# A change to a kernel

A Trainium2 kernel in Tile. Each change is traced through the code before it is run; then its result is given, and at the end why.

## The kernel

This version passes the check below. Parts that the changes do not touch are left out, as marked.

~~~python
from contextlib import ExitStack
import concourse.bass as bass
import concourse.tile as tile
from concourse import mybir
from concourse.masks import make_identity
from concourse._compat import with_exitstack
F32 = mybir.dt.float32
BF = mybir.dt.bfloat16
I32 = mybir.dt.int32
AF = mybir.ActivationFunctionType
ALU = mybir.AluOpType
AX = mybir.AxisListType
PSUM = bass.MemoryType.PSUM
DRAM = bass.MemoryType.DRAM
# ... lines 15 to 34 left out
):
    nc = tc.nc
    P = 128
    N, D = x.shape
    E, A = edge_attr.shape
    L, R = weights.shape[:2]
    NT = (N + P - 1) // P
    NP = NT * P
    K = R * NP
    HI = K // P
    NLAST = N - (NT - 1) * P
    EP, ET = split_edges(E)
    S = P - 1
    T = 4 * ((E // S + 1 + 3) // 4)
    ROWS = T * S + 1
    A1 = A + 1
    W = A + 3
    PAD = float(K + 1)
    DC = D // P
    NB = (R + 1) * DC
    const = ctx.enter_context(tc.tile_pool(name="const", bufs=1))
    dram = ctx.enter_context(tc.tile_pool(name="dram", bufs=1, space=DRAM))
    table = dram.tile([ROWS, W], F32, name="table")
# ... lines 58 to 61 left out
        tc.declare_no_dep(ins.ins, group=group, reason=reason)
        tc.add_to_no_dep_group(group, ins.ins)
    def after_all(ins, earlier):
        for e in earlier:
            tc.add_manual_dep(ins.ins, e.ins.name, mybir.DependencyInfo(
                mybir.DependencyClass.Sync, mybir.DependencyReason.DATA))
    ident = const.tile([P, P], F32, name="ident")
# ... lines 69 to 80 left out
    before = const.tile([P, P], F32, name="before")
    nc.vector.tensor_scalar(before, rel, 0.0, None, op0=ALU.is_gt)
    after = const.tile([P, P], F32, name="after")
    nc.vector.tensor_scalar(after, rel, 0.0, None, op0=ALU.is_lt)
    shift = const.tile([P, P], F32, name="shift")
    nc.vector.tensor_scalar(shift, rel, 1.0, None, op0=ALU.is_equal)
    ones = const.tile([P, P], F32, name="ones")
# ... lines 88 to 90 left out
    ew_sb = const.tile([A1, D], F32, name="ew_sb")
# ... lines 92 to 100 left out
    src_i = const.tile([P, T], I32, name="src_i")
    seg = const.tile([P, T], F32, name="seg")
    row_i = const.tile([P, T], I32, name="row_i")
    GA = 8
    with tc.tile_pool(name="keys", bufs=1) as keys, tc.tile_pool(name="hot", bufs=3) as hot, \
            tc.tile_pool(name="hist", bufs=1, space=PSUM) as hist_p:
# ... lines 107 to 109 left out
        flat = sums.rearrange("(p a) d -> p (a d)", p=P)
# ... lines 111 to 134 left out
        nc.vector.scalar_tensor_tensor(hi, typ_i, float(NT), hi_i, op0=ALU.mult, op1=ALU.add)
        meta = keys.tile([EP, ET, 3], F32, name="meta")
        nc.vector.memset(meta[:, :, 0], 1.0)
        key = keys.tile([EP, ET], F32, name="key")
        nc.vector.scalar_tensor_tensor(key, typ_i, float(NP), dst_i, op0=ALU.mult, op1=ALU.add)
# ... lines 140 to 155 left out
        for t0 in range(0, ET, GA):
# ... lines 157 to 170 left out
        cur, nxt, step = run_a, run_b, 1
# ... lines 172 to 176 left out
        nc.tensor.matmul(first_p, before, count, start=True, stop=False)
        nc.tensor.matmul(first_p, ones, cur, start=False, stop=True)
        first = keys.tile([P, HI], F32, name="first")
        nc.vector.tensor_copy(first, first_p)
        used_p = hist_p.tile([P, HI], F32, name="used_p")
        nc.tensor.matmul(used_p, ident, first, start=True, stop=False, skip_group_check=True)
# ... lines 183 to 185 left out
        with tc.tile_pool(name="rank", bufs=3) as rank, \
                tc.tile_pool(name="rank_p", bufs=2, space=PSUM) as rank_p:
# ... lines 188 to 204 left out
                    same = rank.tile([EP, 4, P], BF, name="same")
# ... lines 206 to 223 left out
                        mine = rank.tile([EP, 2, HI], F32, name="mine")
# ... lines 225 to 235 left out
    with tc.tile_pool(name="prep1", bufs=1) as prep1, tc.tile_pool(name="prep", bufs=3) as prep, \
            tc.tile_pool(name="prep_p", bufs=2, space=PSUM) as prep_p:
        key1 = prep1.tile([P, T], F32, name="key1")
        for t0 in range(0, T, GA):
# ... lines 240 to 246 left out
            turned = prep.tile([A1, GA, P], F32, name="turned")
# ... lines 248 to 270 left out
        done = prep1.tile([P, 1], F32, name="done")
        nc.vector.tensor_scalar(done, row_f, 0.0, None, op0=ALU.is_gt)
# ... lines 273 to 292 left out
    edge = ctx.enter_context(tc.tile_pool(name="edge", bufs=3))
    wpool = ctx.enter_context(tc.tile_pool(name="wpool", bufs=1))
    node = ctx.enter_context(tc.tile_pool(name="node", bufs=1))
    eps = const.tile([P, 1], F32, name="eps")
    nc.vector.memset(eps, EPS)
    def edge_phase(l, x_rows, readers):
        with tc.tile_pool(name=f"edge_p{l}", bufs=3, space=PSUM) as edge_p:
            last, puts = None, []
            for t0 in range(0, T, 2):
                if t0 % GA == 0:
                    g = min(GA, T - t0)
                    at = edge.tile([A1, GA, P], F32, name="at", bufs=2)
                    nc.sync.dma_start(at[:, :g, :].rearrange("a g p -> a (g p)"),
                                      attr_t[:, t0 * P:(t0 + g) * P])
                xs = edge.tile([P, 2, D], F32, name="xs", bufs=2)
# ... lines 308 to 331 left out
                for i in range(2):
                    put = nc.gpsimd.indirect_dma_start(
                        out=sums[:, :],
                        out_offset=bass.IndirectOffsetOnAxis(ap=row_i[:, t0 + i:t0 + i + 1], axis=0),
# ... lines 336 to 345 left out
    def node_phase(l, w_sb, x_in, x_out, puts):
        loads = []
        rows = sums.rearrange("(r c p) d -> c p r d", r=R, p=P)
        with tc.tile_pool(name=f"node_p{l}", bufs=2, space=PSUM) as node_p:
            for c in range(NT):
# ... lines 351 to 364 left out
                o_p = node_p.tile([P, D], F32, name="o_p")
# ... lines 366 to 387 left out
    readers = zeroed
    for l in range(L):
        w_sb = load_weights(l)
        puts = edge_phase(l, x if l == 0 else x_mid[l - 1], readers)
# ... lines 392 to 398 stand in the diff
    E = src.shape[0]
    L, R = weights.shape[:2]
    NT = (N + P - 1) // P
    T = (E + P - 1) // P
    T -= T % -2
    U = T // 2
    assert OCT * A == P
# ... lines 406 to 413 stand in the diff
            reach.append((ASIDE + lo, ASIDE + hi))
        elif lo // RING == hi // RING:
            reach.append((lo % RING, hi % RING))
        else:
            reach.append((0, RING - 1))
    ident, ones, iota_w = consts
# ... lines 420 to 434 stand in the diff
        row = bias_s.tile([P, 1], F32, name="row")
        nc.vector.tensor_copy(row, node_i)
        is_row = bias_s.tile([P, PARTS], F32, name="is_row")
        part = bias_s.tile([P, D], BF, name="part")
        rows_of = bias_s.tile([P, D], F32, name="rows_of")
# ... lines 440 to 447 left out
    x_all = big.tile([P, NT, D], F32, name="x_all")
    acc = big.tile([P, DC + 1, R, ASIDE + 2 * P + WIN], F32, name="acc")
# ... lines 450 to 454 left out
    full_ones = big.tile([P, P], BF, name="full_ones")
# ... lines 456 to 463 left out
    for rows_of in x_mid:
        nc.scalar.dma_start(rows_of[N - P:N, :], x_all[:, NT - 1, :])
    src_r = big.tile(list(src_i.shape), I32, name="src_r")
    src_e = big.tile([P, 2 * FIRST], I32, name="src_e")
    came = big.tile([P, 2 * FIRST, P], F32, name="came")
    came_i = came.bitcast(I32)
    edge = ctx.enter_context(tc.tile_pool(name="edge", bufs=2))
    rows = ctx.enter_context(tc.tile_pool(name="rows", bufs=ROWS))
# ... lines 472 to 488 stand in the diff
            nc.scalar.dma_start(x_all[:, c0:c0 + n, :], x[c0 * P:(c0 + n) * P, :].rearrange("(c p) d -> p c d", p=P))
        if c0 + 6 >= NT - 1:
            last = N - (NT - 1) * P
            nc.scalar.dma_start(x_all[:last, NT - 1, :], x[N - last:, :])
    def load_root(l):
        r_sb = wpool.tile([P, DC, D], F32, name="r_sb")
        nc.sync.dma_start(r_sb, roots[l].rearrange("(c p) e -> p c e", p=P))
        b_sb = wpool.tile([P, D], F32, name="b_sb")
# ... lines 497 to 505 stand in the diff
            nc.vector.tensor_scalar(to, of, float(P), float(there), op0=ALU.is_lt, op1=ALU.mult)
            nc.vector.scalar_tensor_tensor(to, of, float(-P), to, op0=ALU.add, op1=ALU.add)
    def find_came():
        e = 2 * P * order[0]
        nc.scalar.dma_start(came_i.rearrange("p t e -> p (t e)"),
                            src[e:e + 2 * FIRST * P][None, :].to_broadcast([P, 2 * FIRST * P]))
        for t in range(2 * FIRST):
            nc.vector.tensor_scalar(came[:, t, :], came_i[:, t, :], node_i[:, 0:1], None, op0=ALU.is_equal)
    def layer(l, r_sb, b_sb, ats, early, pools):
# ... lines 515 to 522 stand in the diff
        w_sb = wpool.tile([P, R * DC, D], F32, name="w_sb")
        CH = DC + 1 if l == 0 else DC
# ... lines 525 to 561 stand in the diff
                nc.tensor.matmul(ew_ps[q][:, k].rearrange("p i d -> p (i d)"), full_ones[:PARTS, :],
                                 bias.rearrange("p i d -> p (i d)"), start=True, stop=False)
            for k in range(n):
                half = slice(k * 2 * A, (k + 1) * 2 * A)
                nc.tensor.matmul(ew_ps[q][:, k].rearrange("p i d -> p (i d)"), at[half, :],
                                 ew_sb[half].rearrange("p i d -> p (i d)"), start=False, stop=True,
                                 skip_group_check=done + k >= OCT)
        def gather_early(p):
            u = order[p]
            if first_of(p, 2):
                early_next[u // 2] = room(rows, D)
            gather_pair(nc, early_next[u // 2], x_mid[l][:N, :], src_e, u, order[0])
        def complete(q):
            for k in pairs_of(q):
                rest = (r_pool if k else o_pool).tile([P, 2, D], F32, name="r_p" if k else "o_p")
# ... lines 577 to 580 left out
        def weigh(q, pairs=None):
            pairs = pairs_of(q) if pairs is None else pairs
            there = xs[q][:, pairs.start:pairs.stop]
            nc.vector.tensor_mul(there, ew_ps[q][:, pairs.start:pairs.stop], there)
            nc.scalar.activation(there, there, AF.Relu)
        def weigh_last(q, k):
            for i in range(2):
                there = xs[q][:, k, i, :]
                nc.vector.tensor_mul(there, ew_ps[q][:, k, i, :], there)
                nc.scalar.activation(there, there, AF.Relu)
        def one_hot(q):
# ... lines 592 to 601 stand in the diff
            bank, part = banks[span]
            first = opens(u) and part == 0
            if first:
                h_bank[bank] = h_pool.tile([P, 4 * P], F32, name="h_p")
# ... lines 606 to 615 stand in the diff
                                         start=False, stop=(i == 1 and closes(u)), skip_group_check=True)
                return
# ... lines 618 to 624 stand in the diff
            n = D + 1 if l == 0 else D
            h_ss[span] = edge.tile([P, D + 1], F32, name="h_s", bufs=4)
            nc.scalar.activation(h_ss[span][:WK, :n], h_ps[span][:WK, :n], AF.Copy)
        def turn(span):
            for d in range(DC):
                nc.tensor.transpose(h_ps[span][:, d * WK:(d + 1) * WK], h_ss[span][:WK, d * P:(d + 1) * P], ident[:WK, :WK])
            if l == 0:
                nc.tensor.matmul(h_ps[span][:, DC * WK:(DC + 1) * WK], h_ss[span][:WK, D:D + 1].to_broadcast([WK, P]),
# ... lines 633 to 638 stand in the diff
                    place_i[0:1, u0:min(u0 + 8, U)], engines=[mybir.EngineType.DVE], min_val=0,
                    max_val=ASIDE + 2 * P - 1, skip_runtime_bounds_check_because="it is a place in acc")
                places[:] = [u // 8, *loaded]
            place = nc.s_assert_within(places[1 + u % 8], *reach[u],
                                       skip_runtime_bounds_check_because="it is a place in acc")
            there = acc[:, :CH, :, bass.ds(place, WIN)]
            nc.vector.tensor_tensor(there, h_ps[span][:, :CH * WK].rearrange("p (c r w) -> p c r w", c=CH, r=R), there, op=ALU.add)
        def root_turn(c):
            rs[c] = r_pool.tile([P, 2, DC * P], F32, name="r_p")
            for d in range(DC):
                nc.tensor.transpose(rs[c][:, 0, d * P:(d + 1) * P], x_all[:, c, d * P:(d + 1) * P], ident)
        def root_turned(c):
            t_ss[c] = edge.tile([P, DC, P], F32, name="t_s", bufs=1)
            nc.scalar.activation(t_ss[c], rs[c][:, 0, :], AF.Copy)
        def root_mul(c):
            for d in range(DC):
# ... lines 655 to 662 stand in the diff
            n = min(P, N - c * P)
            slot = slot_of(c)
            o_p = o_ps[c, part] = (r_pool if part == 1 and c < 2 else o_pool).tile(
                [P, 2, D], F32, name="r_p" if part == 1 and c < 2 else "o_p")
            for j, r in enumerate(parts_of(c)[part]):
                for d in range(DC):
                    nc.tensor.matmul(o_p[:n, j, :], acc[:, d, r, slot:slot + n], w_sb[:, r * DC + d, :],
                                     start=(d == 0), stop=(d == DC - 1))
            if l == 0 and part == 0:
                for r in range(R):
                    nc.tensor.transpose(o_p[:n, 1, r:r + 1], acc[0:1, DC, r, slot:slot + n], ident[0:1, 0:1])
        def slot_of(c):
            return c % (RING // P) * P if c > 1 else ASIDE + c * P
        def move():
            there = acc[:, :CH, :, ASIDE + P:ASIDE + 2 * P]
# ... lines 678 to 686 left out
        def node_end(c, part):
            n = min(P, N - c * P)
            o_p = o_ps[c, part]
# ... lines 690 to 716 left out
        def load_x0(c):
            n = min(P, N - c * P)
            x0s[c] = edge.tile([P, D], F32, name="x0", bufs=2)
            if n < P:
                nc.vector.memset(x0s[c], 0.0)
            nc.sync.dma_start(x0s[c][:n, :], x[c * P:c * P + n, :])
        node_at = {s: c for c, s in enumerate(starts)}
        turns_of = [node_at[s] for s in sorted(node_at)]
# ... lines 725 to 763 stand in the diff
                if l > 0 and it + 3 < FIRST:
                    complete(pair(3) // 2)
                if pair(3) // 2 != order[-1] // 2:
                    weigh(pair(3) // 2)
            if pair(3) is not None and pair(3) // 2 == order[-1] // 2:
                k = pair(3) % 2
                if pair(3) == order[-1]:
                    weigh_last(pair(3) // 2, k)
                else:
                    weigh(pair(3) // 2, range(k, k + 1))
            if l == 0 and pair(4) is not None and first_of(it + 4, 2):
# ... lines 775 to 780 stand in the diff
                root_turn(root_at[it])
            if it - 2 in root_at:
                root_turned(root_at[it - 2])
            if it - 3 in root_at:
# ... lines 785 to 810 left out
            if pair(3) is not None and first_of(it + 3, 2) and pair(3) // 2 == order[-1] // 2:
                one_hot(pair(3) // 2)
            for span in add_at.get(it, ()):
                add(span)
# ... lines 815 to 821 stand in the diff
GAP = 8
RING = 1024
ASIDE = RING + WIN
ROOTS = 24
GROUP = 8
ROWS = 8
OCT = 4
# ... lines 829 to 844 stand in the diff
            v += 1
# ... lines 846 to 866 stand in the diff
    groups, n = [], 0
    while n < len(spans):
        m = n + 1
        while m < min(n + share, len(spans)) and closes[m] - closes[m - 1] <= 4:
            m += 1
        groups.append(range(n, m))
        n = m
# ... lines 874 to 916 stand in the diff
            assert p <= moved or least[u] >= 2 * P
            assert all(p < starts[c] or least[u] >= P * c for c in range(8, NT, 8))
# ... lines 919 to 934 stand in the diff
    nc = tc.nc
    P = 128
    N, D = x.shape
    E = src.shape[0]
    NT = (N + P - 1) // P
    TC = src_laid.shape[1]
    T = (E + P - 1) // P
# ... lines 942 to 948 stand in the diff
    ones = keep.tile([1, P], F32, name="ones_o")
    nc.vector.memset(ones, 1.0)
    iota_w = keep.tile([P, WK // WIN, WIN + GAP], F32, name="iota_w")
    nc.gpsimd.iota(iota_w, pattern=[[WIN, WK // WIN], [1, WIN + GAP]], base=0, channel_multiplier=0,
                   allow_small_or_imprecise_dtypes=True)
    node_i = keep.tile([P, 1], F32, name="node_i")
    nc.gpsimd.iota(node_i, pattern=[[0, 1]], base=0, channel_multiplier=1, allow_small_or_imprecise_dtypes=True)
    src_i = keep.tile([P, TC], I32, name="src_io")
    seg = keep.tile([P, TC], F32, name="seg_o")
    src_f = keep.tile([P, 2 * FIRST], I32, name="src_f")
    place_i = keep.tile([1, U], I32, name="place_i")
    flag = keep.tile([1, 1], I32, name="flag")
    x_root = keep.tile([P, ROOTS, D], F32, name="x_root")
    with tc.tile_pool(name="look", bufs=1) as look, tc.tile_pool(name="look_p", bufs=2, space=PSUM) as look_p, \
# ... lines 963 to 972 left out
        ends = look.tile([P, 4], F32, name="ends")
        nc.vector.memset(ends, 0.0)
        base_i = look.tile([1, U + 1], I32, name="base_i")
        nc.vector.memset(base_i, 0)
# ... lines 977 to 983 stand in the diff
            gather_pair(nc, first_rows[u // 2], x, src_f, u, K)
        dst_t = look.tile([P, TC], F32, name="dst_t")
        nc.vector.tensor_copy(dst_t, dst_raw)
        base = look.tile([1, U], F32, name="base")
# ... lines 988 to 994 stand in the diff
        nc.tensor.matmul(base_p[:, :U], ones, base_g, start=True, stop=True)
        nc.vector.tensor_sub(limits[:, 0, :], limits[:, 0, :], base)
        nc.vector.scalar_tensor_tensor(limits[:, 1, :], base, 0.01, limits[:, 1, :], op0=ALU.add, op1=ALU.subtract)
        astray = look.tile([1, 1], F32, name="astray")
# ... lines 999 to 1003 left out
        tiles, last = divmod(E, P)
        nc.vector.tensor_reduce(ends[:, 0:1], off[:, :tiles], AX.X, ALU.max)
        nc.vector.tensor_reduce(ends[:, 2:3], off[:, :tiles], AX.X, ALU.min)
        if last:
            nc.vector.tensor_copy(ends[:last, 3:4], off[:last, tiles:tiles + 1])
            nc.vector.tensor_copy(ends[:last, 1:2], ends[:last, 3:4])
            nc.vector.tensor_tensor(ends[:last, 2:3], ends[:last, 2:3], ends[:last, 3:4], op=ALU.min)
        beyond = look.tile([P, 1], F32, name="beyond")
# ... lines 1012 to 1017 stand in the diff
        nc.vector.tensor_reduce(worst, beyond_p, AX.X, ALU.max)
        nc.vector.tensor_tensor(worst, worst, astray, op=ALU.max)
        nc.vector.tensor_scalar(flag, worst, 0.0, None, op0=ALU.is_gt)
# ... lines 1021 to 1027 left out
        nc.vector.tensor_scalar(ring[:, :K], base_g[:, :K], float(ASIDE), None, op0=ALU.add)
        nc.vector.tensor_copy(place_i, ring[:, :U])
        nc.vector.scalar_tensor_tensor(seg[:, :2 * U], typ_t[:, :2 * U], float(WIN), off[:, :2 * U],
                                       op0=ALU.mult, op1=ALU.add)
# ... lines 1032 to 1039 stand in the diff
def laid_out(inputs):
    import numpy as _np
    P = 128
    attr = _np.asarray(inputs["edge_attr_32"])
    E, A = attr.shape
    U = -(-E // (2 * P))
    G = -(-U // GROUP)
    rows = _np.zeros((G * GROUP * 2 * P, A), attr.dtype)
# ... lines 1048 to 1055 left out
def kernel(**inputs):
# ... lines 1057 to 1063 left out
    for name in _INS:
        a = _np.ascontiguousarray(inputs[name])
        arrays[f"in_{name}_dram"] = a
        args.append(nc.dram_tensor(f"in_{name}_dram", a.shape, _mybir.dt.from_np(a.dtype),
                                   kind="ExternalInput").ap())
    for name, a in laid_out(inputs).items():
        arrays[f"in_{name}_dram"] = a
        args.append(nc.dram_tensor(f"in_{name}_dram", a.shape, _mybir.dt.from_np(a.dtype),
                                   kind="ExternalInput").ap())
    shape = tuple(inputs["x"].shape)
    args.append(nc.dram_tensor("out_0_dram", shape, _mybir.dt.float32, kind="ExternalOutput").ap())
# ... lines 1075 to 1078 left out
~~~

## The check

Each version is built for the chip and then run in the instruction-level simulator with its race detector on. The run must end, and the outputs must be finite and agree with the reference within bounds. A version can fail by a data race, a semaphore race, a deadlock, NaN or inf, wrong values, a read of memory that it has not written, or a refusal by the build. The simulator fills memory that was never written with NaN and refuses most reads of bytes that still belong to an earlier tile. Tile gives a tile its slot at its first write; tiles of one tag take their slots in the order in which the code first writes them, while other ready work may be reordered; a deadlock over slots is found when the kernel is built.

## Change 1, to the kernel above

~~~diff
--- before.py
+++ after.py
@@ -392,7 +392,7 @@
         readers = node_phase(l, w_sb, x0 if l == 0 else x_sb, x_mid[l] if l < L - 1 else None, puts)
 @with_exitstack
 def ordered_path(ctx, tc, x, attr_laid, A, weights, roots, biases, edge_w, edge_b, out, src, src_i, seg, place_i, consts, x_root,
-                 first_rows, node_i):
+                 first_rows, node_i, flag, keep):
     nc = tc.nc
     P = 128
     N, D = x.shape
@@ -406,8 +406,10 @@
     DC = D // P
     WK = R * WIN
     AHEAD = 9
-    order, _, _, least, most = schedule(N, E, 1)
-    span_of = {u: s for s in spans_of(N, E) for u in range(*s)}
+    Z = zone_of(N, E)
+    ZU = first_zone(N, E)
+    slots = 2 * (ZU + 2 * -(-NT // 2) - ZU) * P
+    order, _, _, least, most = schedule(N, E, 1, 0)
     reach = []
     for u, (lo, hi) in enumerate(zip(least, most)):
         if u < order[0]:
@@ -420,15 +422,18 @@
     dram = ctx.enter_context(tc.tile_pool(name="dram_o", bufs=1, space=DRAM))
     x_mid = [dram.tile([N + P, D], F32, name=f"x_mid{l}") for l in range(L - 1)]
     ew_all = [dram.tile([P, 4 * D], F32, name=f"ew_all{q}") for q in range(-(-U // 2))]
+    table = dram.tile([slots, D + 2], F32, name="zone_table")
     big = ctx.enter_context(tc.tile_pool(name="big", bufs=1))
-    ew_sb = big.tile([P, 2, D], F32, name="ew_sb")
+    only = ExitStack()
+    early_pool = only.enter_context(tc.tile_pool(name="first", bufs=1, side="right"))
+    ew_sb = early_pool.tile([P, 2, D], F32, name="ew_sb")
     nc.vector.memset(ew_sb, 0.0)
     for j in range(OCT):
         nc.scalar.dma_start(ew_sb[j * A:(j + 1) * A, j % 2, :], edge_w)
-    seed = big.tile([P, 2, D], F32, name="seed")
+    seed = early_pool.tile([P, 2, D], F32, name="seed")
     for i in range(2):
         nc.scalar.dma_start(seed[:, i, :], edge_b[None, :].to_broadcast([P, D]))
-    bias = big.tile([PARTS, 2, D], BF, name="bias")
+    bias = early_pool.tile([PARTS, 2, D], BF, name="bias")
     with tc.tile_pool(name="bias_s", bufs=1) as bias_s:
         left = bias_s.tile([P, D], F32, name="left")
         nc.scalar.dma_start(left, edge_b[None, :].to_broadcast([P, D]))
@@ -472,17 +477,6 @@
     wpool = ctx.enter_context(tc.tile_pool(name="wpool", bufs=1))
     o_pool = ctx.enter_context(tc.tile_pool(name="o_p", bufs=1, space=PSUM))
     r_pool = ctx.enter_context(tc.tile_pool(name="r_p", bufs=1, space=PSUM))
-    at_groups = list(dict.fromkeys(u // GROUP for u in order))
-    def first_of(p, n):
-        return p == 0 or order[p - 1] // n != order[p] // n
-    def last_of(p, n):
-        return p == U - 1 or order[p + 1] // n != order[p] // n
-    def opens(u):
-        p = order.index(u)
-        return p == 0 or span_of[order[p - 1]] != span_of[u]
-    def closes(u):
-        p = order.index(u)
-        return p == U - 1 or span_of[order[p + 1]] != span_of[u]
     def load_x(c0):
         n = min(6, NT - 1 - c0)
         if n > 0:
@@ -497,9 +491,80 @@
         nc.sync.dma_start(b_sb, biases[l:l + 1, :].to_broadcast([P, D]))
         return r_sb, b_sb
     def load_at(g):
-        at = edge.tile([P, GROUP // 2, P], F32, name="at", bufs=2)
+        at = early_pool.tile([P, GROUP // 2, P], F32, name="at", bufs=2)
         nc.sync.dma_start(at.rearrange("p q e -> p (q e)"), attr_laid[g])
         return at
+    zt = 2 * Z
+    meta = early_pool.tile([P, zt, 2], F32, name="meta")
+    slot_i = early_pool.tile([P, zt], I32, name="slot_i")
+    slot_f = early_pool.tile([P, zt], F32, name="slot_f")
+    rank = early_pool.tile([P, zt], F32, name="rank")
+    before = early_pool.tile([P, P], BF, name="before")
+    total = early_pool.tile([P, 5, WK], BF, name="total")
+    blank = early_pool.tile([P, D + 2], F32, name="blank")
+    half_i = keep.tile([P, 1], F32, name="half_i")
+    hots = {}
+    def sort_begin():
+        mine = src_i[:, :zt]
+        nc.vector.tensor_scalar(slot_i, mine, 8, 2, op0=ALU.arith_shift_right, op1=ALU.logical_shift_left)
+        nc.vector.tensor_copy(slot_f, slot_i)
+        nc.vector.tensor_scalar(slot_i, mine, 6, 1, op0=ALU.arith_shift_right, op1=ALU.bitwise_and)
+        nc.vector.scalar_tensor_tensor(slot_f, slot_i, 2.0, slot_f, op0=ALU.mult, op1=ALU.add)
+        nc.vector.tensor_scalar(slot_i, mine, 7, 1, op0=ALU.arith_shift_right, op1=ALU.bitwise_and)
+        nc.vector.scalar_tensor_tensor(slot_f, slot_i, 1.0, slot_f, op0=ALU.mult, op1=ALU.add)
+        nc.vector.tensor_scalar(slot_i, mine, P // 2 - 1, None, op0=ALU.bitwise_and)
+        nc.vector.tensor_copy(meta[:, :, 0], seg[:, :zt])
+        nc.vector.tensor_copy(meta[:, :, 1], slot_i)
+        nc.vector.tensor_scalar(half_i, node_i, float(P // 2), float(-(P // 2)), op0=ALU.is_ge, op1=ALU.mult)
+        nc.vector.tensor_add(half_i, half_i, node_i)
+        nc.vector.tensor_scalar(before[:, :WK], iota_w[:, :, :WIN], node_i, None, op0=ALU.is_gt)
+        nc.vector.tensor_scalar(before[:, WK:], iota_w[:, R - 1, WIN:WIN + P - WK], node_i, None, op0=ALU.is_gt)
+        nc.vector.memset(blank[:, :D + 1], -1.0)
+        nc.vector.memset(blank[:, D + 1:], float(P))
+    def sort_clear(j, n):
+        t0, t1 = slots // P * j // n, slots // P * (j + 1) // n
+        nc.sync.dma_start(table[t0 * P:t1 * P, :].rearrange("(t p) w -> p t w", p=P),
+                          blank[:, None, :].to_broadcast([P, t1 - t0, D + 2]))
+    def sort_hot(g):
+        hots[g] = early_pool.tile([P, 4, WK], BF, name="sort_hot", bufs=2)
+        for i in range(4):
+            t = 4 * g + i
+            nc.vector.tensor_scalar(hots[g][:, i, :], iota_w[:, :, :WIN], slot_f[:, t:t + 1], None, op0=ALU.is_equal)
+            if t == 0:
+                nc.vector.memset(total[:, 0, :], 0.0)
+            elif i == 0:
+                nc.vector.tensor_copy(total[:, 0, :], total[:, 4, :])
+            nc.vector.tensor_add(total[:, i + 1, :], total[:, i, :], hots[g][:, i, :])
+    def sort_count(g):
+        seat = o_pool.tile([P, 2, D], F32, name="o_p")
+        flat = seat.rearrange("p a d -> p (a d)")[:, :4 * WK]
+        nc.tensor.matmul(flat, before, hots[g].rearrange("p t w -> p (t w)"), start=True, stop=False)
+        nc.tensor.matmul(flat, full_ones, total[:, :4].rearrange("p t w -> p (t w)"), start=False, stop=True)
+        nc.vector.tensor_mul(hots[g], flat.rearrange("p (t w) -> p t w", w=WK), hots[g])
+        nc.vector.tensor_reduce(rank[:, 4 * g:4 * g + 4], hots[g], AX.X, ALU.add)
+    def sort_end():
+        most_p = o_pool.tile([P, 2, D], F32, name="o_p")
+        crowd = early_pool.tile([P, 2], F32, name="crowd")
+        nc.vector.tensor_reduce(crowd[:, 0:1], rank, AX.X, ALU.max)
+        nc.vector.tensor_scalar(rank, rank, float(P - 1), None, op0=ALU.min)
+        nc.vector.scalar_tensor_tensor(slot_f, slot_f, float(P), rank, op0=ALU.mult, op1=ALU.add)
+        nc.vector.tensor_copy(slot_i, slot_f)
+        nc.tensor.transpose(most_p[:1, 0, :P], crowd[:, 0:1], ident)
+        nc.vector.tensor_reduce(crowd[:1, 1:2], most_p[:1, 0, :P], AX.X, ALU.max)
+        nc.vector.tensor_scalar(flag, crowd[:1, 1:2], P - 0.5, None, op0=ALU.is_gt)
+    def sort_step(it):
+        n = zt // 4
+        at, odd = divmod(it - SORT_AT, SORT_EVERY)
+        if it == SORT_AT - 4:
+            sort_begin()
+        if 0 <= it - SORT_AT < 10:
+            sort_clear(it - SORT_AT, 10)
+        if odd == 0 and 0 <= at < n:
+            sort_hot(at)
+        if odd == 1 and 0 <= at < n:
+            sort_count(at)
+        if it == SORT_AT + SORT_EVERY * n:
+            sort_end()
     def find_rows():
         mine = src_i[:, 2 * order[0]:2 * (order[0] + FIRST)]
         for to, of, there in ((src_r, src_i, N + P), (src_e, mine, N)):
@@ -515,8 +580,10 @@
         h_pool = pools.enter_context(tc.tile_pool(name="h_p", bufs=2, space=PSUM))
         ew_pool = pools.enter_context(tc.tile_pool(name="ew_p", bufs=OCT // 2, space=PSUM))
         share = 2 if l > 0 else 1
-        _, starts, moved, _, _ = schedule(N, E, share)
-        taken, turns, added, banks = stages(N, E, share)
+        order, starts, moved, _, _ = schedule(N, E, share, l)
+        steps = len(order)
+        taken, turns, added, banks = stages(N, E, share, l)
+        span_of = {u: s for s in spans_in(N, E, l) for u in range(*s)}
         by_step = lambda steps: {p: [s for s in steps if steps[s] == p] for p in set(steps.values())}
         take_at, turn_at, add_at = by_step(taken), by_step(turns), by_step(added)
         x_rows = x if l == 0 else x_mid[l - 1]
@@ -525,37 +592,91 @@
         xs, ew_ps, ohs, h_ps, h_ss, o_ps, rs = {}, {}, {}, {}, {}, {}, {}
         x0s, mvs, oh_bs, t_ss, places = {}, {}, {}, {}, []
         r_next, ats_next, early_next = (None, None), {}, {}
-        seen, h_bank, ew_ss = [0], {}, {}
+        seen, h_bank, ew_ss, zone, hot, waiting = [0], {}, {}, {}, {}, []
+        def first_of(p, n):
+            return p == 0 or order[p - 1] // n != order[p] // n
+        def opens(u):
+            p = order.index(u)
+            return p == 0 or span_of[order[p - 1]] != span_of[u]
+        def closes(u):
+            p = order.index(u)
+            return p == steps - 1 or span_of[order[p + 1]] != span_of[u]
         def gather(u):
+            if u >= ZU:
+                return
             p = order.index(u)
             if p < FIRST:
                 xs[u // 2] = early[u // 2]
             else:
                 if first_of(p, 2):
                     xs[u // 2] = room(rows, D)
-                gather_pair(nc, xs[u // 2], x_rows, src_i if l == 0 else src_r, u)
+                gather_pair(nc, xs[u // 2], x_rows, src_i if l == 0 else src_r, u, after=scatter)
+        def scatter():
+            if waiting:
+                there, q, k, i = waiting.pop(0)
+                t = 4 * q + 2 * k + i
+                put = nc.gpsimd.indirect_dma_start(
+                    out=table[:, :], out_offset=bass.IndirectOffsetOnAxis(ap=slot_i[:, t:t + 1], axis=0),
+                    in_=there[:, k, i, :], in_offset=None)
+                tc.declare_no_dep(put.ins, group="zone", reason="each edge has a row of its own")
+                tc.add_to_no_dep_group("zone", put.ins)
         def pairs_of(q):
-            return range(min(2, U - 2 * q))
+            return range(2 if 2 * q >= ZU else min(2, U - 2 * q))
+        def rows_of(u, i):
+            return xs[u // 2][:, u % 2, i, :]
         def load_ew(q):
+            if 2 * q >= ZU:
+                there = zone[q] = late_pool.tile([P, 2, 2, D + 2], F32, name="zone", bufs=2)
+                xs[q] = there[:, :, :, :D]
+                t = 4 * (q - ZU // 2)
+                nc.sync.dma_start(there.rearrange("p k i w -> p (k i) w"),
+                                  table[t * P:(t + 4) * P, :].rearrange("(t p) w -> p t w", p=P))
+                return
             n = len(pairs_of(q))
-            ew_ss[q] = edge.tile([P, 2, 2, D], F32, name="ew_s", bufs=3)
+            ew_ss[q] = late_pool.tile([P, 2, 2, D], F32, name="ew_s", bufs=3)
             nc.sync.dma_start(ew_ss[q][:, :n].rearrange("p k i d -> p (k i d)"), ew_all[q][:, :n * 2 * D])
         def keep_ew(q):
             n = len(pairs_of(q))
-            ew_s = edge.tile([P, 2, 2, D], F32, name="ew_s", bufs=3)
+            if 2 * q < Z:
+                there = early_pool.tile([P, 2, 2, D + 2], F32, name="keep", bufs=KEEP)
+                nc.scalar.activation(there[:, :, :, :D], ew_ps[q], AF.Copy)
+                nc.vector.tensor_copy(there[:, :, :, D:], meta[:, 4 * q:4 * q + 4, :].rearrange("p (k i) w -> p k i w", k=2))
+                waiting.extend((there, q, k, i) for k in range(2) for i in range(2))
+                return
+            ew_s = early_pool.tile([P, 2, 2, D + 2], F32, name="keep", bufs=KEEP).rearrange("p k i w -> p (k i w)")
+            ew_s = ew_s[:, :4 * D].rearrange("p (k i d) -> p k i d", k=2, i=2)
             nc.scalar.activation(ew_s[:, :n], ew_ps[q][:, :n], AF.Copy)
             nc.sync.dma_start(ew_all[q][:, :n * 2 * D], ew_s[:, :n].rearrange("p k i d -> p (k i d)"))
         def seed_ew(q):
             n = len(pairs_of(q))
             ew_ps[q] = ew_pool.tile([P, 2, 2, D], F32, name="ew_p")
+            if 2 * q >= ZU:
+                for k in range(2):
+                    half = slice(k * (P // 2), (k + 1) * (P // 2))
+                    for i in range(2):
+                        nc.tensor.matmul(ew_ps[q][half, 0, 0, i * P:(i + 1) * P],
+                                         zone[q][:, k, i, D + 1:D + 2].to_broadcast([P, P // 2]), ident,
+                                         start=(i == 0), stop=(i == 1), skip_group_check=True)
+                return
             if l > 0:
                 nc.scalar.activation(ew_ps[q][:, :n], ew_ss[q][:, :n], AF.Copy)
                 return
             if len(ew_ps) > OCT // 2:
                 nc.scalar.activation(ew_ps[q][:, :n], seed[:, None, :, :].to_broadcast([P, n, 2, D]), AF.Copy)
+        def choose(q):
+            hot[q] = late_pool.tile([P, 2, P], F32, name="hot", bufs=2)
+            nc.vector.tensor_scalar(hot[q].rearrange("p i e -> p (i e)"), ew_ps[q][:, 0, 0, :], half_i, None,
+                                    op0=ALU.is_equal)
+        def expand(q):
+            c = 2 * (q - ZU // 2)
+            for k in range(2):
+                half = slice(k * (P // 2), (k + 1) * (P // 2))
+                for i in range(2):
+                    nc.tensor.matmul(ew_ps[q][:, k, i, :], hot[q][half, i, :], x_all[half, min(c + i, NT - 1), :],
+                                     start=(i == 0), stop=(i == 1), skip_group_check=True)
         def make_ew(q):
             n = len(pairs_of(q))
-            at = ats[2 * q // GROUP][:, q % (GROUP // 2), :]
+            at = ats[2 * q // GROUP, 2 * q < Z][:, q % (GROUP // 2), :]
             done = seen[0]
             seen[0] += n
             for k in range(max(0, min(n, OCT - done))):
@@ -592,10 +713,10 @@
             ohs[q] = edge.tile([P, 4, WK], F32, name="oh", bufs=3)
             n = 2 * len(pairs_of(q))
             for i in reversed(range(n)):
-                nc.vector.tensor_scalar(ohs[q][:, i, :], iota_w[:, :, :WIN], seg[:, 4 * q + i:4 * q + i + 1], None,
-                                        op0=ALU.is_equal)
+                at = zone[q][:, i // 2, i % 2, D:D + 1] if q in zone else seg[:, 4 * q + i:4 * q + i + 1]
+                nc.vector.tensor_scalar(ohs[q][:, i, :], iota_w[:, :, :WIN], at, None, op0=ALU.is_equal)
             if l == 0:
-                oh_bs[q] = edge.tile([P, 4, WK], BF, name="oh_b", bufs=3)
+                oh_bs[q] = early_pool.tile([P, 4, WK], BF, name="oh_b", bufs=3)
                 nc.scalar.activation(oh_bs[q][:, :n], ohs[q][:, :n], AF.Copy)
         def reduce(u):
             span = span_of[u]
@@ -606,10 +727,10 @@
             if opens(u):
                 h_ps[span] = h_bank[bank][:, part * D:] if share > 1 else h_bank[bank]
             h_p = h_ps[span]
-            if turned(span):
+            if turned(span, Z):
                 for i in range(2):
                     t = u % 2 * 2 + i
-                    nc.tensor.matmul(h_p[:WK, :D], ohs[u // 2][:, t, :], xs[u // 2][:, u % 2, i, :],
+                    nc.tensor.matmul(h_p[:WK, :D], ohs[u // 2][:, t, :], rows_of(u, i),
                                      start=(i == 0 and first), stop=(i == 1 and closes(u)), skip_group_check=True)
                     if l == 0:
                         nc.tensor.matmul(h_p[:WK, D:D + 1], oh_bs[u // 2][:, t, :], full_ones[:, 0:1],
@@ -618,7 +739,7 @@
             for i in range(2):
                 for d in range(CH):
                     nc.tensor.matmul(h_p[:, d * WK:(d + 1) * WK],
-                                     xs[u // 2][:, u % 2, i, d * P:(d + 1) * P] if d < DC else full_ones,
+                                     rows_of(u, i)[:, d * P:(d + 1) * P] if d < DC else full_ones,
                                      (ohs if d < DC else oh_bs)[u // 2][:, u % 2 * 2 + i, :],
                                      start=(i == 0 and d == 0 and first), stop=(i == 1 and closes(u)), skip_group_check=True)
         def take(span):
@@ -633,6 +754,10 @@
                                  ident[:WK, :WK], start=True, stop=True)
         def add(span):
             u = span[0]
+            if u < Z or u >= ZU:
+                there = acc[:, :CH, :, ASIDE:ASIDE + WIN]
+                nc.vector.tensor_tensor(there, h_ps[span][:, :CH * WK].rearrange("p (c r w) -> p c r w", c=CH, r=R), there, op=ALU.add)
+                return
             if places[:1] != [u // 8]:
                 u0 = u // 8 * 8
                 _, loaded = nc.values_load_multi_w_load_instructions(
@@ -655,8 +780,6 @@
                 nc.tensor.matmul(rs[c][:, 1, :], t_ss[c][:, d, :], r_sb[:, d, :], start=(d == 0), stop=(d == DC - 1))
         def root_keep(c):
             nc.vector.tensor_add(x_root[:, at_root[c], :], rs[c][:, 1, :], b_sb)
-            if l == L - 1:
-                nc.vector.tensor_add(x_all[:, c, :], x_all[:, c, :], x0s[c])
         def parts_of(c):
             return ((0,), (1, 2)) if c else ((0,), (1,), (2,))
         def node_mul(c, part):
@@ -725,39 +848,51 @@
         at_root = {c: (j + 2 * FIRST) % ROOTS for j, c in enumerate(turns_of)}
         root_at = {}
         for j, c in enumerate(turns_of):
-            step = max(3 + int((U - 110) * (1 - (1 - j / NT) ** 0.5)), max(root_at, default=-1) + 6)
+            step = max(3 + int((steps - 110) * (1 - (1 - j / NT) ** 0.5)), max(root_at, default=-1) + 6)
             if j >= ROOTS:
                 step = max(step, starts[turns_of[j - ROOTS]] + 5)
             assert step + 8 <= starts[c]
             root_at[step] = c
+        if l > 0:
+            for p, u in enumerate(order):
+                if u >= ZU:
+                    assert all(p - 5 < starts[c] for c in (u - ZU, u - ZU + 1 - 2 * (u % 2)) if 0 < c < NT)
         for it in range(-11, max(starts) + 8):
             def pair(k):
-                return order[it + k] if 0 <= it + k < U else None
+                return order[it + k] if 0 <= it + k < steps else None
             if pair(AHEAD) is not None:
                 gather(pair(AHEAD))
-            if l < L - 1 and 0 <= it + AHEAD - U < FIRST:
-                gather_early(it + AHEAD - U)
+            if l < L - 1 and 0 <= it + SOON - steps < FIRST:
+                gather_early(it + SOON - steps)
             if l == 0 and it == 20:
                 find_came()
                 find_rows()
             if l > 0 and pair(LOAD_EW) is not None and first_of(it + LOAD_EW, 2):
                 load_ew(pair(LOAD_EW) // 2)
-            if l == 0 and pair(AHEAD) is not None and pair(AHEAD) // GROUP not in ats:
-                ats[pair(AHEAD) // GROUP] = load_at(pair(AHEAD) // GROUP)
+            if l == 0 and pair(AHEAD) is not None and (pair(AHEAD) // GROUP, pair(AHEAD) < Z) not in ats:
+                ats[pair(AHEAD) // GROUP, pair(AHEAD) < Z] = load_at(pair(AHEAD) // GROUP)
+            if l == 0:
+                sort_step(it)
             if l == 0 and it >= -4 and (it + 4) % 20 == 0 and (it + 4) // 20 * 6 < NT - 1:
                 load_x((it + 4) // 20 * 6)
             if it == 10:
                 nc.sync.dma_start(w_sb, weights[l].rearrange("r (c p) e -> p (r c) e", p=P))
-            if l == L - 1 and it + 2 in root_at:
-                load_x0(root_at[it + 2])
-            if l < L - 1 and it == U - 10:
+            if l == L - 1 and it + 3 in node_at:
+                load_x0(node_at[it + 3])
+            if l == L - 1 and it in node_at:
+                c = node_at[it]
+                nc.vector.tensor_add(x_all[:, c, :], x_all[:, c, :], x0s[c])
+            if l < L - 1 and it == steps - 10:
                 r_next = load_root(l + 1)
             if pair(0) is not None:
                 reduce(pair(0))
             for span in take_at.get(it, ()):
                 take(span)
-            if l == 0 and pair(5) is not None and first_of(it + 5, 2):
-                make_ew(pair(5) // 2)
+            if pair(5) is not None and first_of(it + 5, 2):
+                if l == 0:
+                    make_ew(pair(5) // 2)
+                elif pair(5) >= ZU:
+                    expand(pair(5) // 2)
             for span in turn_at.get(it, ()):
                 turn(span)
             if pair(3) is not None and first_of(it + 3, 2):
@@ -775,6 +910,8 @@
                 keep_ew(pair(4) // 2)
             if pair(6) is not None and first_of(it + 6, 2):
                 seed_ew(pair(6) // 2)
+                if pair(6) >= ZU:
+                    choose(pair(6) // 2)
             if it - 6 in root_at:
                 root_keep(root_at[it - 6])
             if it in root_at:
@@ -815,7 +952,11 @@
         return (*r_next, ats_next, early_next)
     with tc.manual_schedule():
         state = (*load_root(0), {}, first_rows)
+        late_pool = None
         for l in range(L):
+            if l == 1:
+                only.close()
+                late_pool = ctx.enter_context(tc.tile_pool(name="late", bufs=1, side="right", reuse_waits="tile"))
             with ExitStack() as pools:
                 state = layer(l, *state, pools)
 WIN = 40
@@ -829,16 +970,38 @@
 PARTS = 3
 FIRST = 6
 LOAD_EW = 10
+SOON = 3
+KEEP = 2
+SORT_AT = 4
+SORT_EVERY = 3
+ZONE_AT = 72
+ZONE_FROM = 12
+ZONE_EVERY = 12
 ASTRAY = 1024
+def zone_of(N, E):
+    P = 128
+    U = -(-E // (2 * P))
+    node = lambda e: N * min(1.0, e / E) ** 2
+    v = 2
+    while v < U and node(2 * P * (v + 2)) * (1 + 3 / (2 * P * (v + 2)) ** 0.5) + 2 <= WIN:
+        v += 2
+    return v
+def last_pairs(N, E):
+    P = 128
+    return int((E * (P / N) ** 0.5 - ASTRAY / 2) / (2 * P)) // 2 * 2
+def first_zone(N, E):
+    return -(-E // (2 * 128 * GROUP)) * GROUP
 def spans_of(N, E):
     P = 128
     U = -(-E // (2 * P))
     K = first_pairs(N, E)
+    Z = zone_of(N, E)
+    last = last_pairs(N, E)
     node = lambda e: N * min(1.0, e / E) ** 2
-    spans, u = [], 0
+    spans, u = [(0, Z)], Z
     while u < U:
         v = u + 1
-        while v < U and v != K:
+        while v < U and v not in (K, last) and (v <= K or (v - K) % ZONE_EVERY):
             wide = node(2 * P * (v + 1)) - node(2 * P * u)
             if wide + 2 + 3 * wide / (2 * P * (v + 1 - u)) ** 0.5 > WIN:
                 break
@@ -846,21 +1009,42 @@
         spans.append((u, v))
         u = v
     return spans
-def turned(span):
-    return span[0] > 0 and span[1] > span[0] + 1
+def zone_pairs(N, E):
+    ZU = first_zone(N, E)
+    return [(ZU + 2 * j, ZU + 2 * j + 2) for j in range(-(-N // 256))]
+def spans_in(N, E, l):
+    spans = spans_of(N, E)
+    return spans if l == 0 else spans[1:] + zone_pairs(N, E)
+def turned(span, Z):
+    return span[0] != Z and span[1] > span[0] + 1
 def first_pairs(N, E):
     P = 128
     U = -(-E // (2 * P))
     done = min(U, -(-int(E * min(1.0, (P / N) ** 0.5)) // (2 * P)) + 4)
     return -(-done // GROUP) * GROUP
-def order_of(N, E):
+def order_of(N, E, l):
     U = -(-E // 256)
     K = first_pairs(N, E)
-    return list(range(K, U)) + list(range(K - 1, -1, -1))
-def stages(N, E, share):
-    order = order_of(N, E)
+    Z = zone_of(N, E)
+    opening = [u for u, _ in spans_of(N, E) if u % 2 == 0 and u >= K]
+    last = last_pairs(N, E)
+    order = list(range(K, U)) + list(range(last - 1, Z - 1, -1))
+    where = lambda w: order.index(min(u for u in opening if u >= w))
+    if l == 0:
+        at = where(K + ZONE_AT)
+        order[at:at] = range(Z - 1, -1, -1)
+    else:
+        for j, (u, v) in enumerate(zone_pairs(N, E)):
+            at = where(K + ZONE_FROM + ZONE_EVERY * j)
+            order[at:at] = range(u, v)
+    at = where(K + ZONE_FROM)
+    order[at:at] = range(K - 1, last - 1, -1)
+    return order
+def stages(N, E, share, l):
+    order = order_of(N, E, l)
+    Z = zone_of(N, E)
     at = {u: p for p, u in enumerate(order)}
-    spans = sorted(spans_of(N, E), key=lambda s: min(at[s[0]], at[s[1] - 1]))
+    spans = sorted(spans_in(N, E, l), key=lambda s: min(at[s[0]], at[s[1] - 1]))
     opens = [min(at[u], at[v - 1]) for u, v in spans]
     closes = [max(at[u], at[v - 1]) for u, v in spans]
     taken, turns, added, banks = {}, {}, {}, {}
@@ -874,43 +1058,45 @@
     for k, group in enumerate(groups):
         done = closes[group[-1]]
         late = k + 2 < len(groups)
-        some = any(turned(spans[n]) for n in group)
+        some = any(turned(spans[n], Z) for n in group)
         by = min(opens[groups[k + 2][0]] - 1, done + (4 if some else 3)) if late else 0
         by = max(by, done + 1 + some)
         for j, n in enumerate(group):
             s = spans[n]
             banks[s] = k, j
             added[s] = by
-            if turned(s):
+            if turned(s, Z):
                 turns[s] = max(done + 1, by - 1)
                 taken[s] = max(done + 1, turns[s] - 1)
             elif late and j < len(group) - 1:
                 added[s] = max(done + 1, by - 1)
     return taken, turns, added, banks
-def schedule(N, E, share):
+def schedule(N, E, share, l):
     P = 128
     U = -(-E // (2 * P))
     NT = -(-N // P)
     K = first_pairs(N, E)
-    spans = spans_of(N, E)
-    order = order_of(N, E)
-    added = {s: p + 1 for s, p in stages(N, E, share)[2].items()}
+    last = last_pairs(N, E)
+    spans = spans_in(N, E, l)
+    order = order_of(N, E, l)
+    added = {s: p + 1 for s, p in stages(N, E, share, l)[2].items()}
     done = []
     for c in range(NT):
         edges = E * min(1.0, (P * (c + 1) / N) ** 0.5)
         u = U if c == NT - 1 else min(U, -(-int(edges) // (2 * P)) + 4)
-        done.append(max(added[s] for s in spans if s[0] >= K and (s[0] < u or s[0] == K)))
+        done.append(max(added[s] for s in spans if K <= s[0] < U and (s[0] < u or s[0] == K)))
     node = lambda e: int(N * min(1.0, max(0.0, e / E)) ** 2)
     least = [node(2 * P * u - ASTRAY) for u in range(U)]
     most = [node(2 * P * u + ASTRAY) for u in range(U)]
     moved = done[1] + 1
     starts = [0] * NT
-    step = moved
+    step = starts[1] = max([moved + 4] + [added[s] for s in spans if last <= s[0] < K])
     for c in range(2, NT):
         step = starts[c] = max(done[c] + 2, step + 4)
-    starts[1] = max([step + 4] + [added[s] for s in spans if s[0] < K and any(most[u] + WIN > P for u in range(*s))])
-    starts[0] = max(max(added.values()), starts[1] + 4)
+    starts[0] = max(max(added.values()), step + 4)
     for u, v in spans:
+        if u >= U:
+            continue
         p = added[u, v]
         if u >= K:
             assert all(p <= starts[c] or least[u] >= P * (c + 1) for c in range(2, NT))
@@ -919,16 +1105,18 @@
             for b in range(RING // P + 1, (most[u] + WIN - 1) // P + 1):
                 assert (moved + 2 if b - RING // P == 1 else starts[b - RING // P] + 4) < p
         else:
-            assert most[u] <= 2 * P and (p <= starts[1] or most[u] + WIN <= P)
+            assert most[u] <= 2 * P and (p <= starts[1] or v <= last)
     return order, starts, moved, least, most
 def room(rows, D):
     return rows.tile([128, 2, 2, D], F32, name="xs", bufs=ROWS)
-def gather_pair(nc, xs, x_rows, src_i, u, u0=0):
+def gather_pair(nc, xs, x_rows, src_i, u, u0=0, after=None):
     for i in range(2):
         t = 2 * (u - u0) + i
         nc.gpsimd.indirect_dma_start(
             out=xs[:, u % 2, i, :], out_offset=None, in_=x_rows[:, :],
             in_offset=bass.IndirectOffsetOnAxis(ap=src_i[:, t:t + 1], axis=0))
+        if after:
+            after()
 @with_exitstack
 def kernel_body(ctx, tc, x, src, dst, edge_attr, edge_type, weights, roots, biases, edge_w,
                             edge_b, attr_laid, src_laid, dst_laid, type_laid, out):
@@ -942,7 +1130,7 @@
     T -= T % -2
     U = T // 2
     WK = 3 * WIN
-    K = schedule(N, E, 1)[0][0]
+    K = schedule(N, E, 1, 0)[0][0]
     keep = ctx.enter_context(tc.tile_pool(name="keep", bufs=1))
     ident = keep.tile([P, P], F32, name="ident_o")
     make_identity(nc, ident)
@@ -977,7 +1165,7 @@
         nc.vector.tensor_scalar(limits, limits, 0.0, float(E), op0=ALU.max, op1=ALU.min)
         nc.vector.scalar_tensor_tensor(limits, limits, N / E ** 2, limits, op0=ALU.mult, op1=ALU.mult)
         first_rows = {}
-        for u in schedule(N, E, 1)[0][:FIRST]:
+        for u in schedule(N, E, 1, 0)[0][:FIRST]:
             if u // 2 not in first_rows:
                 j = 4 * len(first_rows)
                 first_rows[u // 2] = x_root[:, j:j + 4, :].rearrange("p (k i) d -> p k i d", k=2)
@@ -988,7 +1176,8 @@
         nc.vector.tensor_scalar(base, dst_t[0:1, 0:2 * U:2], float(N - 1), 0.0, op0=ALU.min, op1=ALU.max)
         base_g = look.tile([1, U], F32, name="base_g")
         nc.vector.tensor_copy(base_g, base)
-        for u, v in spans_of(N, E):
+        nc.vector.memset(base_g[:, :zone_of(N, E)], 0.0)
+        for u, v in spans_of(N, E)[1:]:
             if v > u + 1:
                 nc.vector.tensor_copy(base_g[:, u + 1:v], base[:, u:u + 1].to_broadcast([1, v - u - 1]))
         base_p = look_p.tile([P, 512], F32, name="base_p", bufs=1)
@@ -1012,6 +1201,9 @@
         nc.vector.tensor_tensor(beyond, ends[:, 0:1], ends[:, 1:2], op=ALU.max)
         nc.vector.tensor_scalar(beyond, beyond, float(1 - WIN), None, op0=ALU.add)
         nc.vector.scalar_tensor_tensor(beyond, ends[:, 2:3], -1.0, beyond, op0=ALU.mult, op1=ALU.max)
+        tail = look.tile([P, 1], F32, name="tail")
+        nc.vector.tensor_reduce(tail, dst_t[:, :2 * last_pairs(N, E)], AX.X, ALU.max)
+        nc.vector.scalar_tensor_tensor(beyond, tail, float(1 - P), beyond, op0=ALU.add, op1=ALU.max)
         beyond_p = look_p.tile([1, P], F32, name="beyond_p", bufs=1)
         nc.tensor.transpose(beyond_p, beyond, ident)
         worst = look.tile([1, 1], F32, name="worst")
@@ -1032,8 +1224,9 @@
     unordered = nc.values_load(flag[0:1, 0:1], min_val=0, max_val=1)
     with tc.If(unordered == 0):
         ordered_path(tc, x, attr_laid, edge_attr.shape[1], weights, roots, biases, edge_w, edge_b, out, src, src_i, seg, place_i,
-                     (ident, ones, iota_w), x_root, first_rows, node_i)
-    with tc.If(unordered > 0):
+                     (ident, ones, iota_w), x_root, first_rows, node_i, flag, keep)
+    again = nc.values_load(flag[0:1, 0:1], min_val=0, max_val=1)
+    with tc.If(again > 0):
         general_path(tc, x, src, dst, edge_attr, edge_type, weights, roots, biases, edge_w, edge_b, out)
 _INS = ['x', 'src', 'dst', 'edge_attr_32', 'edge_type_3', 'L0_gnn_weights', 'L0_gnn_roots',
         'L0_gnn_biases', 'L0_gnn_edge_w', 'L0_gnn_edge_b']
~~~

### Trace

1. The diff, in order.
 - `ordered_path` takes `flag` and `keep`. `Z`, `ZU`, `slots` and DRAM `table` [slots, D+2] are new.
 - `ew_sb`, `seed`, `bias`, `at` and `oh_b` move to right-side pool `first`, closed at l == 1. Pool `late` follows with `ew_s`, `zone`, `hot`.
 - The `sort_*` helpers write `slot_i`, `slot_f`, `rank`, `meta`, `before`, `total`, `blank`, `half_i`, `flag`. They borrow PSUM tag `o_p` and clear `table`.
 - `order`, `opens`, `closes` and `first_of` become per layer.
 - `gather` gains `scatter`. `load_ew`, `seed_ew`, `choose` and `expand` build zone pairs in layers l > 0.
 - `add` gets a static window at ASIDE.
 - The x0 add moves from `root_keep` to step `it in node_at`; early gathers move to SOON=3.
 - `order_of`, `stages` and `schedule` change. `starts[1]` moves from near the end to `max([moved + 4] + ...)`, and the chain for c = 2.. starts from it.
 - The `tail` check, the `base_g` memset and the re-read of `flag` as `again` are new.

2. Sort arithmetic. The key is 4*(src>>8) + 2*bit6 + bit7. `load_ew` reads row blocks t..t+3 as (k, i), so k is bit 6 and i is bit 7. `expand` uses partitions `half` = 64k.. and chunk c+i, which match. `before[:, WK:]` takes `iota_w[:, R-1, 40:48]` = 120..127, so all 128 columns are written. `flat` is 4*120 = 480 fp32, inside one bank. bf16 counts are exact to 256, and an overfull slot gives a rank above 127.5 and sets `flag`, so `again` runs the general path. This closes.

3. Is anything in `table` unwritten when read? `sort_clear` covers slots//P blocks in ten pieces, `(slots // P * j // n)`, ending exactly at slots//P. Blank rows carry seg -1 and index 128. `one_hot` and `choose` match neither (0..119, 0..63), so those rows contribute zero. Only the scatters join group "zone", so clear-to-scatter and scatter-to-load dependences remain tracked.

4. `keep` has two slots. `keep_ew(q)` queues four scatters after that step's gather; the next two steps' gathers pop two each. They are issued before the next `keep_ew`, so the slot is free in code order. Closes.

5. PSUM flags in `seed_ew`: each half has start on i=0, which clears the bank's bits on that half's quadrants, and i=1 overwrites clear bits. The Trainium skill's PSUM page gives the zero region as bank × written quadrants. In `expand`, k picks the bank (2*256 fp32 = 2 KiB), so the row tiles at 0 and 64 write different banks. Closes.

6. x_all reads. `expand` for pair position p is issued at p-5, and the build asserts `p - 5 < starts[c]`. The x0 add at `it in node_at` is therefore later. The load three steps earlier has two x0 slots with starts at least four apart. Closes.

7. The moved `starts[1]`: which PSUM tag does chunk 1 need? `node_mul` has `(r_pool if part == 1 and c < 2 else o_pool).tile(...)`, and `parts_of(1)` is `((0,), (1, 2))`. Chunk 1, part 1 takes tag `r_p`, with `r_pool` at bufs=1. Before the change `starts[1]` was at least `step + 4` after every other chunk's start, when the roots were finished (`step + 8 <= starts[c]`). Now it comes early.

8. Who holds `r_p` then? `root_turn(c)` allocates it at s, `root_turned` reads at s+2, `root_mul` (TensorE) writes `rs[c][:, 1, :]` from s+3, and `root_keep` reads at s+6. The root steps are `max(3 + int((steps - 110)*(1 - (1 - j/NT)**0.5)), prev + 6)`. N and E are not printed. Sample sizes consistent with the constants are N=4096, E=65536: U=256, K=56, NT=32, 16 zones, last opening K+192=248.
 - Then steps is about 260, and the first term at j=6 is 3+int(150*0.099)=17, against 41 from the +6 chain.
 - So roots sit at 5, 11, 17, 23, 29, 35, 41, 47, ... up to 191, spaced exactly six.
 - At s+6 `root_keep` and the next `root_turn` are adjacent lines, so `r_p` changes hands with nothing between.

9. Where is `starts[1]`? `done[1]` concerns pairs up to about 64+4=68, that is K+12, plus zone pair and tail insertions. `moved + 4` and the tail's added steps land at about position 30 to 45, amid those roots. The calls of `node_mul` stand in lines left out, but they hang on `node_at`, a few steps after the start.

10. Consequence. `node_mul(1, 1)` issues its TensorE matmul into a new `r_p` tile while a root's `rs[c]` holds the only slot. The slot frees after `root_keep`, which needs that root's `root_mul`, a TensorE instruction later in code order under `tc.manual_schedule()`. TensorE matmuls start in program order (the Trainium skill, TensorE page), so the node matmul waits for a release behind itself: a cycle. Could a spacing above six open a gap? The node tile also lives until `node_end`, so a gap of several steps would be needed; the slope (steps-110)/(2*NT) gives that only for far more pairs per chunk. At such sizes the zone's slots would exceed their 128 rows.

11. Other places. `move` writes `acc[..., ASIDE+P:ASIDE+2*P]`, and tail adds can now precede it; lines 678 to 686, which decide whether it adds or copies, are left out. `sort_count` borrows `o_p` from step 7 on, and its tile is finished at once by `tensor_mul`, before chunk starts near 35; `sort_end` similarly. The SOON=3 early gathers come after the last high chunk's start by roughly ten steps, as the descending pairs down to Z stand last. SBUF totals cannot be formed.

12. Weighing. The strongest finding is step 10: one `r_p` slot, with chunk 1's node work now among the roots. It is independent of timing and would be found while slots are assigned. The unseen call lines and the unprinted sizes leave doubt. A lost tail add in `move` would come later, as wrong values. The forecast is a deadlock over the `r_p` slot.

Verdict before the run: it deadlocks (chance of passing: 30 in 100).

### Result

The version deadlocked.

~~~text
DeadlockException: Deadlock detected!
Tile at_1881 (needed by I-1882, InstDMACopy from kernel.py::495) is waiting for a slot of tag 'at' (without tag= or offset=, a tile's tag is its name) of pool 'first' (bufs=2); all of that tag's slots are held by at_1644, at_915.
Tile r_p_1906 (needed by I-1907, InstMatmult from kernel.py::792) is waiting for a slot of tag 'r_p' (without tag= or offset=, a tile's tag is its name) of pool 'r_p' (bufs=1); all of that tag's slots are held by r_p_1840.
Tile xs_2104 (needed by I-2107, InstDMACopy from kernel.py::1115) is waiting for a slot of tag 'xs' (without tag= or offset=, a tile's tag is its name) of pool 'rows' (bufs=8); all of that tag's slots are held by xs_1637, xs_1705, xs_1767, xs_1817, xs_1874, xs_1959, xs_2015, xs_2058.
If the tiles on a line above must be live at the same time, raise bufs= for their tag or give some of them another tag.
  line 1268, in kernel: with _tile.TileContext(nc) as tc:
~~~

## Trying a fix

Step 10 found it: r_p_1906, from node_mul's matmul, is chunk 1's part 1; r_p_1840 is a root tile whose root_keep comes later. Roots must stand clear of starts[1]. The at and xs waits likely follow, but pairs below last also pin an at slot.

~~~diff
--- before.py
+++ after.py
@@ -677,5 +677,5 @@
         def make_ew(q):
             n = len(pairs_of(q))
-            at = ats[2 * q // GROUP, 2 * q < Z][:, q % (GROUP // 2), :]
+            at = ats[2 * q // GROUP, (2 * q < Z) + (2 * q < last_pairs(N, E))][:, q % (GROUP // 2), :]
             done = seen[0]
             seen[0] += n
@@ -852,4 +852,6 @@
             if j >= ROOTS:
                 step = max(step, starts[turns_of[j - ROOTS]] + 5)
+            if starts[1] - 7 < step < starts[1] + 8:
+                step = starts[1] + 8
             assert step + 8 <= starts[c]
             root_at[step] = c
@@ -870,6 +872,8 @@
             if l > 0 and pair(LOAD_EW) is not None and first_of(it + LOAD_EW, 2):
                 load_ew(pair(LOAD_EW) // 2)
-            if l == 0 and pair(AHEAD) is not None and (pair(AHEAD) // GROUP, pair(AHEAD) < Z) not in ats:
-                ats[pair(AHEAD) // GROUP, pair(AHEAD) < Z] = load_at(pair(AHEAD) // GROUP)
+            if l == 0 and pair(AHEAD) is not None:
+                at_key = (pair(AHEAD) // GROUP, (pair(AHEAD) < Z) + (pair(AHEAD) < last_pairs(N, E)))
+                if at_key not in ats:
+                    ats[at_key] = load_at(at_key[0])
             if l == 0:
                 sort_step(it)
@@ -974,5 +978,5 @@
 KEEP = 2
 SORT_AT = 4
-SORT_EVERY = 3
+SORT_EVERY = 2
 ZONE_AT = 72
 ZONE_FROM = 12
~~~

The last root before chunk 1 is kept before starts[1], and the next turns eight steps after it, so r_p is free between. The at key reloads a group split at last. At the trace's sample sizes the sort now ends at step 28, before chunk 1 takes o_p near 29. Roots slip by at most 14 steps, which their assert likely allows. The left-out node calls, move and the space total remain risks. Chance of passing: 57 in 100.

The patched version passed the check.

The run bears out the `r_p` cycle and the gap around `starts[1]`; nothing was run on a chip. The patch cures the fault for the check by keeping root and node tiles apart, giving up the old root spacing there. No run tested the `at` key or `SORT_EVERY = 2` alone. That constant does not follow `starts`, so `sort_step` is the place to mend for other sizes.

## Why change 1 failed

In a manual schedule that orders the waiting engine, when all slots of a tag are held, an instruction may wait for one only if some holder's release needs no later work on the waiting engine, directly or through another engine. Here the waiting engine is TensorE, whose matmuls start in program order, and the tag `r_p` has `bufs=1`. Before the change, `starts[1]` was at least `step + 4`, behind chunks 2 onward, and `assert step + 8 <= starts[c]` had the roots of all chunks but 0 finished by then. The node tile and the root tiles never met.

On a chip. The build stops while the instructions are being ordered, so no program exists and nothing reaches a chip.

The trace in hindsight. Steps 7 to 10 decided it: tag `r_p`, `bufs=1`, chunk 1 moved among roots six steps apart.

Step 7 is false in "after every other chunk's start": the old code set `starts[0]` at least four steps after `starts[1]`, so chunk 0 came later. Step 11 is false in "from step 7 on": `sort_count` first runs at step 5, where `divmod(it - SORT_AT, SORT_EVERY)` gives (0, 1). Nor do its uses of `o_p` end before starts near 35: at the sizes assumed in step 8 `zone_of` gives Z = 24, so the last `sort_count` is at step 38 and `sort_end` at step 40. Neither error touches the finding about `r_p`.

Step 9 rested on assumed N and E, and on left-out calls of `node_mul`. Step 11 closed `sort_count` on those same assumed sizes. The patched version shortens the sort, so the run does not show whether the old sort steps would have deadlocked over `o_p`. As for its `move` doubt, the patched version leaves those lines unchanged and passes.

To carry over. When a change moves a work item earlier in a manual schedule, check each tag it allocates against the holders now live at that step. If they fill all its slots and the schedule orders the waiting engine, at least one must be released without later work on the waiting engine.
